# A change to a kernel

A Trainium2 kernel in raw Bass. Each change is traced through the code before it is run; then its result is given, and at the end why.

## The inputs

From the reference program:

~~~python
kernel_name = 'mk_sandwich_d2_jaxref_r8_311a29'
~~~

The reference program's inputs, by name, type and shape:

~~~text
L0_attn_x: float32 [1, 1024, 512]
L0_attn_Wq: float32 [512, 512]
L0_attn_Wkv: float32 [512, 256]
L0_attn_Wo: float32 [512, 512]
L0_attn_bo: float32 [512]
L0_ffn_gate_t: int32 [1792, 512]
L0_ffn_up_t: int32 [1792, 512]
L0_ffn_down_t: int32 [512, 1792]
L0_ffn_gate_s: float32 [1792]
L0_ffn_up_s: float32 [1792]
L0_ffn_down_s: float32 [512]
L1_ffn_gate_w: float32 [1376, 512]
L1_ffn_up_w: float32 [1376, 512]
L1_ffn_down_w: float32 [512, 1376]
L1_ffn_gate_a: float32 [16, 512]
L1_ffn_gate_b: float32 [1376, 16]
L1_ffn_up_a: float32 [16, 512]
L1_ffn_up_b: float32 [1376, 16]
L1_ffn_down_a: float32 [16, 1376]
L1_ffn_down_b: float32 [512, 16]
~~~

## The kernel

This version passes the check below. Parts that the changes do not touch are left out, as marked.

~~~python
from contextlib import ExitStack
import concourse.bass as bass
from concourse import mybir
P = 128
T, D = 1024, 512
NT, ND = T // P, D // P
H, G, HD = 32, 8, 16
REP = H // G
TERMS = ((0, 0), (0, 1), (1, 0), (1, 1), (0, 2), (2, 0))
QROWS = HD * len(TERMS)
MROWS = 3
RING = 3
LEAD = 6
UNITS = REP * (NT // 2) * 3
NEG = -1.0e30
LN_EPS = 1.0e-5
FF0, FF1, RANK = 1792, 1376, 16
N0, N1 = FF0 // P, -(-FF1 // P)
TAIL = FF1 - (N1 - 1) * P
FF1P = N1 * P
LAGS = D // 2 + 1
TOPK = 6
SENT = -3.0e38
PICKED = 3.0e38
CH, SUB = T // 2, 4
F32, F16, BF16, I32 = mybir.dt.float32, mybir.dt.float16, mybir.dt.bfloat16, mybir.dt.int32
ALU = mybir.AluOpType
ACT = mybir.ActivationFunctionType
def row_tile(pos):
    return NT - 1 - (pos - LEAD) % NT
def unit(pos, h, c):
    before = sum(REP * len(chunks(row_tile(i))) for i in range(pos))
    return before + len(chunks(row_tile(pos))) * h + c
def chunks(qt):
    if qt < NT // 2:
        return [(0, (qt + 1) * P, True)]
    return [(0, D, False), (D, (qt + 1) * P, True)]
EARLY_UNITS = REP * len(chunks(row_tile(0)))
AHEAD_UNITS = UNITS + unit(LEAD, 0, 0)
class Chain:
    def __init__(self, engine, sem, base=0):
        self.engine, self.sem, self.n = engine, sem, base
    def later(self, instruction):
        self.n = self.n + 1
        instruction.then_inc(self.sem, 1)
    def settle(self):
        self.engine.wait_ge(self.sem, self.n)
    def __call__(self, instruction):
        self.later(instruction)
        self.settle()
def build(nc, x_in, Wq, Wkv, Wo, bo, gate_t, up_t, down_t, gate_s, up_s, down_s,
          gate_w, up_w, down_w, gate_a, gate_b, up_a, up_b, down_a, down_b, dft, power, inverse, out):
    with ExitStack() as ctx:
        def sb(name, shape, dt=F32):
            return ctx.enter_context(nc.sbuf_tensor(name, shape, dt))
        def sem(name):
            return ctx.enter_context(nc.semaphore(name))
        def dram(name, shape, dt=F32):
            return nc.dram_tensor(name, shape, dt, kind="Internal").ap()
        ARENA = 202.5
        arena = sb("arena", [P, int(ARENA * 256)])
        def room(kib, shape, dt=F32):
            n = 1
            for k in shape:
                n *= k
            words = -(-n * (4 if dt in (F32, I32) else 2) // 4)
            start = int(kib * 256)
            assert start + words <= ARENA * 256
            v = arena[:, start:start + words]
            v = v if dt == F32 else v.bitcast(dt)
            names = "abcd"[:len(shape)]
            if len(shape) > 1:
                v = v.rearrange("p (" + " ".join(names) + ") -> p " + " ".join(names),
                                **{names[i]: shape[i] for i in range(len(shape))})
            return v
        x = room(0, [NT, D])
        pc = [room(16 + 4 * i, [2, T], BF16) for i in range(3)]
        res = room(28, [2, T])
        w0g = room(37, [ND, FF0], F16)
        w0u = room(51, [ND, FF0], F16)
        w0d = room(65, [N0, D], BF16)
        probs = room(80, [2, REP, T])
        qt6 = room(112, [RING, REP, T], BF16)
        kt6 = room(136, [G, T], BF16)
        ctxt = room(152, [ND, T])
        wo = room(168, [ND, D])
        osb = room(176, [T])
        recb = room(180, [T])
        ctxn = room(184, [T])
        vall = room(188, [NT, G, HD])
        junk = room(192, [REP, D], BF16)
        vcur = room(196, [NT, 32])
        strip = room(197, [D], BF16)
        wq = room(80, [ND, D])
        wkv = room(88, [ND, 2 * G * HD])
        wk = room(92, [ND, P])
        xnt = room(96, [ND, T])
        xn = room(152, [NT, D])
        prep_p = room(96, [2, 2, D])
        prep_n = room(104, [2, 4, D], F16)
        prep_dp = room(29, [FF1])
        prep_dn = [room(80, [2, FF1P], F16), room(85.5, [2, FF1P], F16)]
        prep_de = room(91, [FF1])
        prep_pw = room(96.375, [FF1])
        dft_sb = room(16, [2, ND, D], F16)
        pow_sb = room(24, [2, ND, LAGS], F16)
        inv_sb = room(28.5, [2, ND, D], F16)
        w1d = room(37, [2, N1, D], F16)
        spec = [room(101.75, [ND, CH]), room(67.25, [ND, CH])]
        sq = [room(109.75, [2, CH]), room(75.25, [2, CH])]
        w1g = room(80, [2, ND, FF1], F16)
        w1u = room(101.5, [2, ND, FF1], F16)
        xt = room(123, [2, 2, ND, CH], F16)
        y = room(139, [SUB, D])
        corr = [room(113.75, [SUB, D + 2]), room(59, [SUB, D + 2])]
        u_sb = room(147, [2, CH])
        wspec = room(152, [ND, CH])
        sqp = room(160, [2, ND, CH], F16)
        wt = room(168, [2, ND, CH], F16)
        nat = room(180.25, [SUB, 2, D], F16)
        hid = room(188.25, [2, 2, CH], F16)
        hs = room(192.25, [2, CH])
        sg = room(196.25, [2, CH])
        expc = room(176, [2, D])
        picked = room(200.25, [D + 2])
        mx = sb("mx", [P, REP, NT])
        mx2 = sb("mx2", [P, REP, NT // 2])
        mr = sb("mr", [P, REP, NT])
        m3 = sb("m3", [P, P], BF16)
        mt = sb("mt", [P, P], BF16)
        dens = sb("dens", [P, 32])
        recs = sb("recs", [P, 32])
        ident = sb("ident", [P, P])
        stats = sb("stats", [P, NT, 6])
        mv = sb("mv", [P, NT, 2])
        var = sb("var", [P, NT])
        rstd = sb("rstd", [P, NT])
        nw = sb("nw", [P, 3, NT])
        qp_d = dram("qp_d", [3, H * HD, T], BF16)
        kp_d = dram("kp_d", [3, G * HD, T], BF16)
        mt_d = dram("mt_d", [G, P, P], BF16)
        den_d = dram("den_d", [G, REP, T])
        rec_d = dram("rec_d", [G, REP, T])
        ps = ctx.enter_context(nc.psum_tensor("ps", [P, 8, 512], F32))
        def s_bank(g, u):
            if isinstance(g, int) and EARLY_UNITS <= UNITS * g + u < AHEAD_UNITS:
                return ps[:, (UNITS * g + u) % 4, :]
            return ps[:, u % 2, :]
        st_bank = lambda n: ps[:, 2 + 2 * (n % 2):4 + 2 * (n % 2), :]
        o_bank = ps[:, 6:8, :]
        o_flat = o_bank.rearrange("p b n -> p (b n)")
        x_loaded = [sem("x_loaded0"), sem("x_loaded1")]
        wkv_loaded, wq_loaded, wo_loaded = sem("wkv_loaded"), sem("wq_loaded"), sem("wo_loaded")
        ident_ready, ident_zero = sem("ident_ready"), sem("ident_zero")
        strip_ready = sem("strip_ready")
        dve_passed, pool_passed, sp_passed = sem("dve_passed"), sem("pool_passed"), sem("sp_passed")
        dve_chain, late_chain, pool_chain = sem("dve_chain"), sem("late_chain"), sem("pool_chain")
        xn_ready, xnt_psum, xnt_ready = sem("xn_ready"), sem("xnt_psum"), sem("xnt_ready")
        wk_ready = sem("wk_ready")
        proj_psum, v_psum, v_ready = sem("proj_psum"), sem("v_psum"), sem("v_ready")
        piece0, res_ready, pieces_ready = sem("piece0"), sem("res_ready"), sem("pieces_ready")
        pieces_stored = [sem("pieces_stored0"), sem("pieces_stored1")]
        kt_loaded, qt_loaded, ones_ready = sem("kt_loaded"), sem("qt_loaded"), sem("ones_ready")
        s_ready, s_taken = sem("s_ready"), sem("s_taken")
        m3_ready, mt_ready, mt_stored, m_loaded = sem("m3_ready"), sem("mt_ready"), sem("mt_stored"), sem("m_loaded")
        st_ready, p_ready, masked, pv_done, vcur_ready = sem("st_ready"), sem("p_ready"), sem("masked"), sem("pv_done"), sem("vcur_ready")
        o_taken, den_stored, den_loaded = sem("o_taken"), sem("den_stored"), sem("den_loaded")
        rec_ready, rec_stored, rec_loaded = sem("rec_ready"), sem("rec_stored"), sem("rec_loaded")
        ctx_ready, ctx_stored, ctx_stored_last = sem("ctx_ready"), sem("ctx_stored"), sem("ctx_stored_last")
        out_done = sem("out_done")
        def rsqrt(link, n):
            v, r = var[:, 0:n], rstd[:, 0:n]
            link(nc.vector.tensor_scalar(r.bitcast(I32), v.bitcast(I32), -0.5, float(0x5F3759DF), ALU.mult, ALU.add))
            for _ in range(3):
                link(nc.vector.tensor_tensor(nw[:, 0, 0:n], r, r, ALU.mult))
                link(nc.vector.scalar_tensor_tensor(out=nw[:, 1, 0:n], in0=nw[:, 0, 0:n], scalar=-0.5, in1=v,
                                                    op0=ALU.mult, op1=ALU.mult))
                link(nc.vector.scalar_tensor_tensor(out=r, in0=nw[:, 1, 0:n], scalar=1.5, in1=r,
                                                    op0=ALU.add, op1=ALU.mult))
        XS, WS, TS = 2.0 ** 10, 2.0 ** 8, 2.0 ** 10
        EXPONENT = 0x7F800000
        y_ready, y_free = sem("y_ready"), sem("y_free")
        tr_done = [sem(f"tr_done{j}") for j in range(8)]
        nat_ready = sem("nat_ready")
        rows_loaded = sem("rows_loaded")
        scales0_loaded, scales0_ready = sem("scales0_loaded"), sem("scales0_ready")
        w0_cast = [sem(f"w0_cast{i}") for i in range(3)]
        w0_loaded = [sem(f"w0_loaded{i}") for i in range(3)]
        lora_added = sem("lora_added")
        lora_clear, lora_split, lora_stacked = sem("lora_clear"), sem("lora_split"), sem("lora_stacked")
        lora_w_loaded = [sem(f"lora_w_loaded{i}") for i in range(4)]
        lora_in, lora_ready, lora_taken = sem("lora_in"), sem("lora_ready"), sem("lora_taken")
        lora_stored = [sem(f"lora_stored{i}") for i in range(4)]
        prep_loaded = [sem("prep_loaded0"), sem("prep_loaded1")]
        prep_done = sem("prep_done")
        prep_stored = [sem("prep_stored0"), sem("prep_stored1")]
        exps_ready, pw_stored, pw_loaded = sem("exps_ready"), sem("pw_stored"), sem("pw_loaded")
        prep_chain = sem("prep_chain")
        pd_loaded, pd_used, pd_done, pd_stored = sem("pd_loaded"), sem("pd_used"), sem("pd_done"), [sem("pd_stored0"), sem("pd_stored1")]
        drow_stored, drow_loaded = sem("drow_stored"), sem("drow_loaded")
        w1_loaded = [sem(f"w1_loaded{i}") for i in range(3)]
        tables_loaded, inverse_loaded = sem("tables_loaded"), sem("inverse_loaded")
        gu_ready, gu_free, sg_ready, hs_ready, hi_ready, hid_ready, down_done = (
            sem("gu_ready"), sem("gu_free"), sem("sg_ready"), sem("hs_ready"), sem("hi_ready"), sem("hid_ready"), sem("down_done"))
        f_ready, f_taken, sq_ready, sqh_ready, sqp_ready, c_ready = (
            sem("f_ready"), sem("f_taken"), sem("sq_ready"), sem("sqh_ready"), sem("sqp_ready"), sem("c_ready"))
        top_ready, e_ready = sem("top_ready"), sem("e_ready")
        wf_ready, wf_taken, prod_ready, prodh_ready, prodp_ready = (
            sem("wf_ready"), sem("wf_taken"), sem("prod_ready"), sem("prodh_ready"), sem("prodp_ready"))
        f1_ready = sem("f1_ready")
        x_done, pick_done = sem("x_done"), sem("pick_done")
        w16_d = [dram("w0g_d", [FF0, D], F16), dram("w0u_d", [FF0, D], F16), dram("w0d_d", [D, FF0], BF16)]
        lora_d = dram("lora_d", [2, FF1, D])
        lorad_d = dram("lorad_d", [D, FF1])
        w1n_d = dram("w1n_d", [4, FF1, D], F16)
        w1dn_d = dram("w1dn_d", [2, D, FF1P], F16)
        pw_d = dram("pw_d", [FF1P])
        drow_d = dram("drow_d", [D])
        row_b = sb("row_b", [P, D], F32)
        sc0 = sb("sc0", [P, 4, N0])
        ex0 = sb("ex0", [P, 4, N0])
        e1 = sb("e1", [P, 2, N1])
        ie1 = sb("ie1", [P, 2, 1])
        gs1 = sb("gs1", [P, N1])
        r1 = sb("r1", [P, N1])
        pw1 = sb("pw1", [P, N1])
        f1 = sb("f1", [P, ND])
        top = sb("top", [P, 8])
        ntop = sb("ntop", [P, 2])
        etop = sb("etop", [P, 8])
        wsum = sb("wsum", [P, 8])
        rsum = sb("rsum", [P, 8])
        notdc = sb("notdc", [P, 1])
        NB = 2 * N1 + ND
        A_AT = (0, D, 2 * D)
        NA = 2 * D + FF1
        lora_a = room(112, [NA])
        lora_ares = room(122, [NA])
        lora_ap = room(37, [3, NA], BF16)
        lora_at = room(51.5, [NA], BF16)
        lora_bs = room(56.5, [NB, P], BF16)
        lora_bt = room(63, [NB, P], BF16)
        lora_b = room(69.5, [NB, RANK])
        lora_bres = room(71.25, [NB, RANK])
        lora_out = room(176, [4, D])
        lora_w = room(152, [4, D])
        lora_jobs = [(m, n, 0) for m in range(2) for n in range(N1)] + [(2, n, j) for n in range(ND) for j in range(4)]
        AT0 = {"rows": 5, "correlate": 7, "lags": 8, "spectrum": 13}
        AT1 = {"spectrum": 4, "pieces": 5, "back": 6}
        def bank(stage, c, i):
            if c and stage == "correlate":
                return 4 + i
            n = 2 * N0 + AT1.get(stage, 0) if c else N0 + AT0.get(stage, N0)
            return (2 * (n % 2) + i) % 4
        def height(m, n):
            return TAIL if m < 2 and n == N1 - 1 else P
        def sp_early(sp):
            sp.dma_start(sc0[:, 0, :], gate_s.rearrange("(n p) -> p n", p=P), allow_slow_non_contiguous=True).then_inc(scales0_loaded, 16)
            sp.dma_start(sc0[:, 1, :], up_s.rearrange("(n p) -> p n", p=P), allow_slow_non_contiguous=True).then_inc(scales0_loaded, 16)
            sp.dma_start(row_b[:, :], bo.rearrange("(a d) -> a d", a=1).broadcast_to([P, D])).then_inc(rows_loaded, 16)
        def sp_lora(sp):
            full = (N1 - 1) * P
            for m, b in enumerate((gate_b, up_b)):
                sp.dma_start(lora_b[:, m * N1:(m + 1) * N1 - 1, :], b[0:full, :].rearrange("(n p) r -> p n r", p=P)).then_inc(lora_in, 16)
                sp.dma_start(lora_b[0:TAIL, (m + 1) * N1 - 1, :], b[full:FF1, :]).then_inc(lora_in, 16)
            sp.dma_start(lora_b[:, 2 * N1:NB, :], down_b.rearrange("(n p) r -> p n r", p=P)).then_inc(lora_in, 16)
            for at, a in zip(A_AT, (gate_a, up_a, down_a)):
                sp.dma_start(lora_a[0:RANK, at:at + a.shape[1]], a).then_inc(lora_in, 16)
        def sp_lora_stack(sp):
            sp.wait_ge(lora_split, 1)
            sp.dma_start_transpose(lora_bt[:, :, :], lora_bs.rearrange("p n c -> p (n c)")).then_inc(lora_stacked, 16)
            for t, (_, piece) in enumerate(TERMS):
                sp.dma_start(lora_at[RANK * t:RANK * (t + 1), :], lora_ap[0:RANK, piece, :]).then_inc(lora_stacked, 16)
        def lora_tile(w, m, n, j):
            if m < 2:
                return w[m][n * P:n * P + height(m, n), :]
            return w[2][n * P:(n + 1) * P, j * (FF1 // 4):(j + 1) * (FF1 // 4)]
        def sp_weights0(sp, i):
            sp.wait_ge(w0_cast[i], 16)
            sp.dma_start_transpose((w0g, w0u, w0d)[i], w16_d[i]).then_inc(w0_loaded[i], 16)
        def transposes(sp, use, dst):
            for i in range(SUB):
                sp.wait_ge(nat_ready, SUB * use + i + 1)
                sp.dma_start_transpose(dst.rearrange("p i c n -> p (i c) n")[:, :, i * P:(i + 1) * P],
                                       nat[:, i, :, :].rearrange("p i d -> p (i d)")).then_inc(tr_done[use], 16)
        def prep_load(sp, ht, b, h):
            sp.dma_start(prep_p[0:h, b, :, :], lora_d[:, bass.ds(ht * P, h), :].rearrange("m p d -> p m d")).then_inc(prep_loaded[b], 16)
        def prep_store(sp, ht, b, h):
            sp.wait_ge(prep_done, 2 * (ht + 1))
            sp.dma_start(w1n_d[:, bass.ds(ht * P, h), :].rearrange("i p d -> p i d"), prep_n[0:h, b, :, :]).then_inc(prep_stored[b], 16)
        def down_load(sp, o):
            if o > 0:
                sp.wait_ge(pd_used, o)
            sp.dma_start(prep_dp, lorad_d[o * P:(o + 1) * P, :]).then_inc(pd_loaded, 16)
        def down_store(sp, o):
            sp.wait_ge(pd_done, o + 1)
            sp.dma_start(w1dn_d[:, o * P:(o + 1) * P, :].rearrange("i p n -> p i n"), prep_dn[o % 2]).then_inc(pd_stored[o % 2], 16)
        def sp_rest(sp):
            all_lora_stored(sp)
            for ht in range(2):
                prep_load(sp, ht, ht, P)
            for c in range(2):
                transposes(sp, c, xt[:, c])
            sp.wait_ge(y_free, 4 * 2)
            sp.dma_start(row_b[:, :], down_s.rearrange("(a d) -> a d", a=1).broadcast_to([P, D])).then_inc(rows_loaded, 16)
            with sp.Fori(0, (N1 - 3) // 2) as pair:
                for b in range(2):
                    prep_store(sp, 2 * pair + b, b, P)
                    prep_load(sp, 2 * pair + b + 2, b, P)
            prep_store(sp, N1 - 3, 0, P)
            prep_load(sp, N1 - 1, 0, TAIL)
            prep_store(sp, N1 - 2, 1, P)
            prep_store(sp, N1 - 1, 0, TAIL)
            sp.wait_ge(exps_ready, 1)
            sp.dma_start(pw_d.rearrange("(n p) -> p n", p=P), pw1[:, :], allow_slow_non_contiguous=True).then_inc(pw_stored, 16)
            down_load(sp, 0)
            sp.dma_start(dft_sb, dft.rearrange("i (c p) n -> p i c n", p=P)).then_inc(tables_loaded, 16)
            sp.dma_start(pow_sb, power.rearrange("i (c p) n -> p i c n", p=P)).then_inc(tables_loaded, 16)
            sp.wait_ge(pw_stored, 16)
            sp.dma_start(prep_pw[:, :], pw_d[0:FF1].rearrange("(a n) -> a n", a=1).broadcast_to([P, FF1])).then_inc(pw_loaded, 16)
            transposes(sp, 2, xt[:, 0])
            for o in range(2):
                down_load(sp, o + 1)
                down_store(sp, o)
            transposes(sp, 3, wt)
            down_load(sp, 3)
            for o in range(2, ND):
                down_store(sp, o)
            sp.wait_ge(pd_used, ND)
            sp.dma_start(inv_sb, inverse.rearrange("i (c p) n -> p i c n", p=P)).then_inc(inverse_loaded, 16)
            sp.wait_ge(f1_ready, 1)
            sp.dma_start(drow_d.rearrange("(n p) -> p n", p=P), f1[:, :], allow_slow_non_contiguous=True).then_inc(drow_stored, 16)
            for b in range(2):
                sp.wait_ge(pd_stored[b], 16 * ND // 2)
            sp.wait_ge(prep_stored[0], 16 * (N1 // 2 + 1))
            sp.wait_ge(prep_stored[1], 16 * (N1 // 2))
            for piece in range(2):
                sp.dma_start_transpose(w1g[:, piece], w1n_d[piece]).then_inc(w1_loaded[0], 16)
            sp.wait_ge(prodp_ready, 4)
            for piece in range(2):
                sp.dma_start_transpose(w1u[:, piece], w1n_d[2 + piece]).then_inc(w1_loaded[1], 16)
            transposes(sp, 4, xt[:, 1])
            sp.wait_ge(gu_ready, 2 * N0)
            for piece in range(2):
                sp.dma_start_transpose(w1d[:, piece], w1dn_d[piece]).then_inc(w1_loaded[2], 16)
            transposes(sp, 5, xt[:, 0])
            sp.wait_ge(y_free, 4 * 5)
            sp.wait_ge(drow_stored, 16)
            sp.dma_start(row_b[:, :], drow_d.rearrange("(a d) -> a d", a=1).broadcast_to([P, D])).then_inc(drow_loaded, 16)
            transposes(sp, 6, wt)
            transposes(sp, 7, xt[:, 1])
            for c in range(2):
                sp.wait_ge(x_done, c + 1)
                sp.dma_start(out[0].rearrange("(t p) d -> p t d", p=P)[:, SUB * c:SUB * (c + 1), :],
                             x[:, SUB * c:SUB * (c + 1), :]).then_inc(out_done, 16)
            sp.wait_ge(out_done, 32)
        def norm_add(dve, link, q, k, c, take, use):
            for i in range(SUB):
                dve.wait_ge(y_ready, SUB * q + i + 1)
                take(i).then_inc(y_free, 1)
                dve.wait_ge(y_free, SUB * k + i + 1)
                link.later(nc.vector.bn_stats(stats[:, i, :], y[:, i, :]))
            xc = x[:, SUB * c:SUB * (c + 1), :]
            def moments():
                link.settle()
                for i in range(SUB):
                    link.later(nc.vector.bn_aggr(mv[:, i, :], stats[:, i, :]))
                link.settle()
                link(nc.vector.tensor_scalar(var[:, 0:SUB], mv[:, 0:SUB, 1], LN_EPS, None, ALU.add))
                rsqrt(link, SUB)
            moments()
            for i in range(SUB):
                link.later(nc.vector.tensor_scalar(y[:, i, :], y[:, i, :], mv[:, i, 0:1], rstd[:, i:i + 1],
                                                   ALU.subtract, ALU.mult))
            link.settle()
            if use is None:
                nc.vector.tensor_tensor(xc, xc, y, ALU.add).then_inc(x_done, 1)
                dve.wait_ge(x_done, c + 1)
                return
            link(nc.vector.tensor_tensor(xc, xc, y, ALU.add))
            for i in range(SUB):
                link.later(nc.vector.bn_stats(stats[:, i, :], xc[:, i, :]))
            moments()
            link(nc.vector.tensor_scalar(rstd[:, 0:SUB], rstd[:, 0:SUB], XS, None, ALU.mult))
            for i in range(SUB):
                link.later(nc.vector.tensor_scalar(y[:, i, :], xc[:, i, :], mv[:, i, 0:1], rstd[:, i:i + 1],
                                                   ALU.subtract, ALU.mult))
            link.settle()
            pieces(dve, link, use, y)
        def pieces(dve, link, use, v):
            if use > 0:
                dve.wait_ge(tr_done[use - 1], 16 * SUB)
            for i in range(SUB):
                link.later(nc.vector.tensor_copy(nat[:, i, 0, :], v[:, i, :]))
            link.settle()
            for i in range(SUB):
                nc.vector.tensor_tensor(nat[:, i, 1, :], v[:, i, :], nat[:, i, 0, :], ALU.subtract).then_inc(nat_ready, 1)
            dve.wait_ge(nat_ready, SUB * (use + 1))
        def exponent(link, to, of, least):
            link(nc.vector.tensor_scalar(to.bitcast(I32), of.bitcast(I32), EXPONENT, None, ALU.bitwise_and))
            link(nc.vector.tensor_scalar(to, to, least, None, ALU.max))
        def inverse_of(link, to, of, shift):
            link(nc.vector.tensor_scalar(to.bitcast(I32), of.bitcast(I32), -1.0, float((254 + shift) << 23), ALU.mult, ALU.add))
        def lora_pieces(dve, link):
            dve.wait_ge(lora_in, 16 * 8)
            b, r, p = lora_b[:, :, :], lora_bres[:, :, :], lora_bs.rearrange("p n (s r) -> p n s r", r=RANK)
            slots = [[t for t in range(len(TERMS)) if TERMS[t][0] == piece] for piece in range(3)]
            a, ar = lora_a[0:RANK, :], lora_ares[0:RANK, :]
            ap = [lora_ap[0:RANK, i, :] for i in range(3)]
            link.later(nc.vector.tensor_copy(p[:, :, slots[0][0], :], b))
            link(nc.vector.tensor_copy(ap[0], a))
            link.later(nc.vector.tensor_tensor(r, b, p[:, :, slots[0][0], :], ALU.subtract))
            link(nc.vector.tensor_tensor(ar, a, ap[0], ALU.subtract))
            link.later(nc.vector.tensor_copy(p[:, :, slots[1][0], :], r))
            link(nc.vector.tensor_copy(ap[1], ar))
            link.later(nc.vector.tensor_tensor(p[:, :, slots[2][0], :], r, p[:, :, slots[1][0], :], ALU.subtract))
            for piece in range(2):
                for t in slots[piece][1:]:
                    link.later(nc.vector.tensor_copy(p[:, :, t, :], p[:, :, slots[piece][0], :]))
            link.settle()
            nc.vector.tensor_tensor(ap[2], ar, ap[1], ALU.subtract).then_inc(lora_split, 1)
        def scales0(dve, link):
            dve.wait_ge(scales0_loaded, 32)
            exponent(link, ex0[:, 0, :], sc0[:, 0, :], 2.0 ** -40)
            exponent(link, ex0[:, 1, :], sc0[:, 1, :], 2.0 ** -40)
            inverse_of(link, ex0[:, 2, :], ex0[:, 0, :], 0)
            inverse_of(link, ex0[:, 3, :], ex0[:, 1, :], 0)
            link(nc.vector.tensor_scalar(sc0[:, 2, :], sc0[:, 0, :], 1.0 / XS, None, ALU.mult))
            link(nc.vector.tensor_tensor(sc0[:, 3, :], sc0[:, 1, :], ex0[:, 2, :], ALU.mult))
            link(nc.vector.tensor_scalar(sc0[:, 3, :], sc0[:, 3, :], 1.0 / (32 * XS), None, ALU.mult))
            link(nc.vector.tensor_tensor(sc0[:, 3, :], sc0[:, 3, :], ex0[:, 3, :], ALU.mult))
            link(nc.vector.tensor_tensor(ex0[:, 0, :], ex0[:, 0, :], ex0[:, 1, :], ALU.mult))
            link(nc.vector.tensor_scalar(ex0[:, 0, :], ex0[:, 0, :], 32.0, None, ALU.mult))
            dve.wait_ge(w0_loaded[2], 16)
            for ht in range(N0):
                nc.vector.tensor_scalar(w0d[:, ht, :], w0d[:, ht, :], ex0[:, 0, ht:ht + 1], None, ALU.mult).then_inc(scales0_ready, 1)
        def prepare_hidden(dve, link):
            link(nc.vector.memset(e1[:, :, :], 1.0))
            def tile(ht, b, h, use):
                chain = Chain(dve, prep_chain, PREP_LINKS * ht)
                p, e = prep_p[0:h, b, :, :], e1[0:h, :, bass.ds(ht, 1)]
                dve.wait_ge(prep_loaded[b], 16 * (use + 1))
                chain(nc.vector.tensor_reduce(e, p, mybir.AxisListType.X, ALU.max, apply_absolute_value=True))
                exponent(chain, e, e, 2.0 ** -60)
                inverse_of(chain, ie1[0:h, :, :], e, 8)
                if not isinstance(use, int) or use > 0:
                    dve.wait_ge(prep_stored[b], 16 * use)
                for m in range(2):
# ... lines 449 to 465 left out
        PREP_LINKS = 6
# ... lines 467 to 480 left out
        def scaled_pieces(dve, link, v, e, ie, high, low, done, stored):
            link(nc.vector.tensor_reduce(e, v, mybir.AxisListType.X, ALU.max, apply_absolute_value=True))
            exponent(link, e, e, 2.0 ** -60)
            inverse_of(link, ie, e, 8)
            if stored:
                dve.wait_ge(*stored)
            link(nc.vector.tensor_scalar(high, v, ie, None, ALU.mult))
            nc.vector.scalar_tensor_tensor(out=low, in0=v, scalar=ie, in1=high, op0=ALU.mult, op1=ALU.subtract).then_inc(done, 1)
        def correlations(dve, link, c, i):
            dve.wait_ge(c_ready, SUB * c + i + 1)
            cr, p = corr[c][:, i, :], ps[:, bank("correlate", c, i), :]
            link(nc.vector.tensor_scalar(cr[:, 0:LAGS], p[:, 0:LAGS], 2.0 ** -14, None, ALU.mult))
            nc.vector.tensor_scalar(cr[:, LAGS:D], p[:, D - LAGS:0:-1], 2.0 ** -14, None, ALU.mult).then_inc(y_free, 1)
            dve.wait_ge(y_free, SUB * (3, 6)[c] + i + 1)
# ... lines 495 to 508 left out
        def softmax_sums(dve, link, c):
            r = rsum[:, SUB * c:SUB * (c + 1)]
            dve.wait_ge(e_ready, SUB * (c + 1))
            link(nc.vector.reciprocal(r, wsum[:, SUB * c:SUB * (c + 1)]))
            link(nc.vector.tensor_scalar(r, r, 2.0 ** -22, None, ALU.mult))
# ... lines 514 to 540 left out
            def add_bias(i):
                return nc.vector.tensor_tensor(y[:, i, :], ps[:, 4 + i, :], row_b[:, :], ALU.add)
            def by_row_scale(i):
                return nc.vector.tensor_tensor(y[:, i, :], ps[:, 4 + i, :], row_b[:, :], ALU.mult)
# ... lines 545 to 552 left out
            def weights(c, use):
                link(nc.vector.memset(corr[c][:, :, D:D + 2], SENT))
                for i in range(SUB):
                    correlations(dve, link, c, i)
                for i in range(SUB):
                    top_lags(dve, link, c, i)
                pieces(dve, link, use, y)
                softmax_sums(dve, link, c)
            def rolled(c, k, use):
                norm_add(dve, link, 4 + c, k, c,
                         lambda i: nc.vector.tensor_scalar(y[:, i, :], ps[:, bank("back", c, i), :], rsum[:, SUB * c + i:SUB * c + i + 1],
                                                           None, ALU.mult), use)
# ... lines 565 to 575 left out
        def lora_bank(k):
            return 6 + k % 2 if k < LORA_LATE[0] else 4 + (k - LORA_LATE[0]) % 4
        def lora_load(act, k):
            src = lora_tile((gate_w, up_w, down_w), *lora_jobs[k])
            act.dma_start(lora_w[0:src.shape[0], k % 4, 0:src.shape[1]], src).then_inc(lora_w_loaded[k % 4], 16)
        def lora_store(act, k):
            act.wait_ge(lora_added, k + 1)
            dst = lora_tile((lora_d[0], lora_d[1], lorad_d), *lora_jobs[k])
            act.dma_start(dst, lora_out[0:dst.shape[0], k % 4, 0:dst.shape[1]]).then_inc(lora_stored[k % 4], 16)
            if k + 4 < len(lora_jobs):
                lora_load(act, k + 4)
        def lora_take(act, k):
            m, n, _ = lora_jobs[k]
            h, w = (height(m, n), D) if m < 2 else (P, FF1 // 4)
            act.wait_ge(lora_ready, k + 1)
            if k >= 4:
                act.wait_ge(lora_stored[k % 4], 16 * (k // 4))
            nc.scalar.copy(lora_out[0:h, k % 4, 0:w], ps[0:h, lora_bank(k), 0:w]).then_inc(lora_taken, 1)
            if k >= 2:
                lora_store(act, k - 2)
        LORA_IN = {j: range(4 * (j - 2), 4 * (j - 1)) for j in range(2, 1 + ND)}
        LORA_LATE = range(LORA_IN[ND][-1] + 1, len(lora_jobs))
        def all_lora_stored(engine):
            for k in range(4):
                engine.wait_ge(lora_stored[k], 16 * len(lora_jobs[k::4]))
        def spectrum(act, c, ft):
            k = 4 * c + ft
            act.wait_ge(f_ready, k + 1)
            nc.scalar.activation(spec[c][:, ft, :], ps[:, bank("rows", c, ft), :], ACT.Copy, scale=1.0 / (XS * TS)).then_inc(f_taken, 1)
            if k >= 2:
                act.wait_ge(sqp_ready, k - 1)
            nc.scalar.activation(sq[c][:, k % 2, :], ps[:, bank("rows", c, ft), :], ACT.Square, scale=1.0 / (4 * XS * TS)).then_inc(sq_ready, 1)
            if c:
                act.wait_ge(y_ready, 5 * SUB)
            act.wait_ge(sq_ready, k + 1)
            nc.scalar.copy(sqp[:, 0, ft, :], sq[c][:, k % 2, :]).then_inc(sqh_ready, 1)
        def lag_terms(act, c, i):
            k = SUB * c + i
            act.wait_ge(top_ready, k + 1)
            nc.scalar.activation(etop[:, 0:TOPK], top[:, 0:TOPK], ACT.Exp, bias=ntop[:, 0:1],
                                 accum_out=wsum[:, k:k + 1]).then_inc(act_chain, 1)
            act.wait_ge(act_chain, k + 1)
            if k >= 2:
                act.wait_ge(pick_done, k - 1)
            nc.scalar.activation(expc[:, i % 2, :], corr[c][:, i, 0:D], ACT.Exp, bias=ntop[:, 0:1]).then_inc(e_ready, 1)
        act_chain = sem("act_chain")
        def act_rest(act):
            act.wait_ge(scales0_ready, 1)
            act_ffn(act, 0, N0, lambda ht: sc0[:, 2, ht], lambda ht: sc0[:, 3, ht], P, 0, 2)
            def rows_spectrum(c):
                for ft in range(ND):
                    spectrum(act, c, ft)
            def first_spectrum():
                act.wait_ge(prep_stored[0], 16 * (N1 // 2 + 1))
                act.wait_ge(prep_stored[1], 16 * (N1 // 2))
                rows_spectrum(0)
            act_ffn(act, N0, N0, lambda ht: sc0[:, 2, ht], lambda ht: sc0[:, 3, ht], P, 1, 3,
                    {AT0["rows"]: first_spectrum, AT0["spectrum"]: lambda: weight_spectrum(act, 0),
                     **{AT0["lags"] + i: lambda i=i: lag_terms(act, 0, i) for i in range(SUB)}})
            product_high(act, 0)
            rows_spectrum(1)
            act_ffn(act, 2 * N0, N1, lambda ht: gs1[:, ht], lambda ht: r1[:, ht], TAIL, 2, 5,
                    {0: lambda: [lag_terms(act, 1, i) for i in range(SUB)], AT1["spectrum"]: lambda: weight_spectrum(act, 1),
                     AT1["pieces"]: lambda: product_high(act, 1)})
            act_ffn(act, 2 * N0 + N1, N1, lambda ht: gs1[:, ht], lambda ht: r1[:, ht], TAIL, 3, 7)
        def weight_spectrum(act, c):
            for ft in range(ND):
                act.wait_ge(wf_ready, 4 * c + ft + 1)
                if c:
                    act.wait_ge(prod_ready, 4)
                nc.scalar.activation(wspec[:, ft, :], ps[:, bank("spectrum", c, ft), :], ACT.Copy, scale=16.0 / TS).then_inc(wf_taken, 1)
        def product_high(act, c):
            act.wait_ge(c_ready, SUB * (c + 1))
            for k in range(4):
                act.wait_ge(prod_ready, 4 * c + k + 1)
                ft = (k // 2) + 2 * (k % 2)
                nc.scalar.copy(sqp[:, 0, ft, :], prod[c][k]).then_inc(prodh_ready, 1)
        def looped(engine, start, end, body):
            if end - start > 1:
                with engine.Fori(start, end) as ht:
                    body(ht)
            elif end > start:
                body(start)
        def all_tiles(engine, tiles, steps, inserts, first):
            start = first
            for at in sorted(inserts):
                if first <= at < tiles:
                    looped(engine, start, at, steps)
                    inserts[at]()
                    start = at
            looped(engine, start, tiles - 1, steps)
        def act_ffn(act, base, tiles, gate_scale, up_scale, tail, before, q, inserts={}):
            def tile(ht, h, first):
                n = base + ht
                b = n % 2
                act.wait_ge(gu_ready, n + 1)
                if not first or base > 0:
                    act.wait_ge(hs_ready, n - 1)
                gsc, usc = gate_scale(bass.ds(ht, 1)), up_scale(bass.ds(ht, 1))
                nc.scalar.activation(sg[0:h, b, :], ps[0:h, 2 * b, :], ACT.Silu, scale=gsc[0:h, :]).then_inc(sg_ready, 1)
                nc.scalar.activation(u_sb[0:h, b, :], ps[0:h, 2 * b + 1, :], ACT.Copy, scale=usc[0:h, :]).then_inc(gu_free, 1)
            def high(ht, h, first):
                n = base + ht
                act.wait_ge(hs_ready, n + 1)
                if not first:
                    act.wait_ge(down_done, n - 1 - before)
                elif before:
                    act.wait_ge(y_ready, SUB * q)
                nc.scalar.copy(hid[0:h, 0, n % 2, :], hs[0:h, n % 2, :]).then_inc(hi_ready, 1)
            def steps(ht):
                tile(ht, P, False)
                high(ht - 1, P, False)
# ... lines 688 to 698 left out
        def pool_lora(pool):
            for k, (m, n, j) in enumerate(lora_jobs):
                h, w = (height(m, n), D) if m < 2 else (P, FF1 // 4)
                pool.wait_ge(lora_taken, k + 1)
                pool.wait_ge(lora_w_loaded[k % 4], 16 * (k // 4 + 1))
                nc.gpsimd.tensor_tensor(lora_out[0:h, k % 4, 0:w], lora_out[0:h, k % 4, 0:w], lora_w[0:h, k % 4, 0:w],
                                        ALU.add).then_inc(lora_added, 1)
        def pool_rest(pool):
            pool_ffn(pool, 0, N0, P)
            pool_ffn(pool, N0, N0, P, {AT0["rows"]: lambda: power_low(pool, 0)})
            product_low(pool, 0)
            power_low(pool, 1)
            pool_ffn(pool, 2 * N0, N1, TAIL, {AT1["pieces"]: lambda: product_low(pool, 1)})
            pool_ffn(pool, 2 * N0 + N1, N1, TAIL)
        def power_low(pool, c):
            for ft in range(ND):
                pool.wait_ge(sqh_ready, 4 * c + ft + 1)
                nc.gpsimd.tensor_tensor(sqp[:, 1, ft, :], sq[c][:, ft % 2, :], sqp[:, 0, ft, :], ALU.subtract).then_inc(sqp_ready, 1)
        def product_low(pool, c):
            for k in range(4):
                pool.wait_ge(prodh_ready, 4 * c + k + 1)
                ft = (k // 2) + 2 * (k % 2)
                nc.gpsimd.tensor_tensor(sqp[:, 1, ft, :], prod[c][k], sqp[:, 0, ft, :], ALU.subtract).then_inc(prodp_ready, 1)
        def pool_ffn(pool, base, tiles, tail, inserts={}):
            def product(ht, h, first):
                n = base + ht
                pool.wait_ge(gu_free, n + 1)
                pool.wait_ge(sg_ready, n + 1)
                if not first or base > 0:
                    pool.wait_ge(hid_ready, n - 1)
                    pool.wait_ge(hi_ready, n - 1)
                nc.gpsimd.tensor_tensor(hs[0:h, n % 2, :], sg[0:h, n % 2, :], u_sb[0:h, n % 2, :], ALU.mult).then_inc(hs_ready, 1)
            def low(ht, h, first):
                n = base + ht
                pool.wait_ge(hi_ready, n + 1)
                nc.gpsimd.tensor_tensor(hid[0:h, 1, n % 2, :], hs[0:h, n % 2, :], hid[0:h, 0, n % 2, :], ALU.subtract).then_inc(hid_ready, 1)
# ... lines 735 to 739 left out
            def steps(ht):
                product(ht, P, False)
                low(ht - 1, P, False)
# ... lines 743 to 746 left out
        TWO = ((0, 0), (0, 1))
        THREE = ((0, 0), (0, 1), (1, 0))
        def lora_job(pe, k, m, n, j):
            if k < LORA_LATE[0]:
                if k >= 2:
                    pe.wait_ge(lora_taken, k - 1)
            elif k >= LORA_LATE[2]:
                pe.wait_ge(lora_taken, max(LORA_LATE[0], k - 3))
            h, w = (height(m, n), D) if m < 2 else (P, FF1 // 4)
            nc.tensor.matmul(ps[0:h, lora_bank(k), 0:w], lora_bt[0:QROWS, m * N1 + n, 0:h],
                             lora_at[0:QROWS, A_AT[m] + j * w:A_AT[m] + (j + 1) * w], start=True, stop=True).then_inc(lora_ready, 1)
        def pe_rest(pe):
# ... lines 759 to 761 left out
            def out_rows(c, i, chunks_of_ctx):
                for kt in chunks_of_ctx:
                    last = nc.tensor.matmul(ps[:, 4 + i, :], ctxt[:, kt, (SUB * c + i) * P:(SUB * c + i + 1) * P], wo[:, kt, :],
                                            start=kt == 0, stop=kt == ND - 1)
                return last
# ... lines 767 to 779 left out
            def banks_free(n):
                pe.wait_ge(gu_free, n)
                pe.wait_ge(sg_ready, n)
            def rows_spectrum(c, free):
                pe.wait_ge(tr_done[(2, 4)[c]], 16 * SUB)
                for ft in range(ND):
                    free(ft)
                    product(pe, ps[:, bank("rows", c, ft), :], lambda w, kt: dft_sb[:, w, kt, ft * P:(ft + 1) * P],
                            lambda r, kt: xt[:, c, r, kt, :], f_ready)
            def correlate(c, free):
                pe.wait_ge(sqp_ready, 4 * (c + 1))
                for i in range(SUB):
                    free(i)
                    product(pe, ps[:, bank("correlate", c, i), 0:LAGS], lambda w, kt: sqp[:, w, kt, i * P:(i + 1) * P],
                            lambda r, kt: pow_sb[:, r, kt, :], c_ready)
            def weight_spectra(c, free):
                pe.wait_ge(tr_done[(3, 6)[c]], 16 * SUB)
                for ft in range(ND):
                    free(ft)
                    product(pe, ps[:, bank("spectrum", c, ft), :], lambda w, kt: dft_sb[:, w, kt, ft * P:(ft + 1) * P],
                            lambda r, kt: wt[:, r, kt, :], wf_ready)
            def back(c, free):
                pe.wait_ge(prodp_ready, 4 * (c + 1))
                for i in range(SUB):
                    free(i)
                    product(pe, ps[:, bank("back", c, i), :], lambda w, kt: sqp[:, w, kt, i * P:(i + 1) * P],
                            lambda r, kt: inv_sb[:, r, kt, :], y_ready)
            def stages(base, c, at):
                run = {}
                for ht, stage, taken, n in at:
                    def free(i, ht=ht):
                        if i % 2 == 0:
                            banks_free(base + ht - 1 + i // 2)
                    def before(stage=stage, free=free, taken=taken, n=n):
                        stage(c, free)
                        pe.wait_ge(taken, n - 2)
                    run.setdefault(ht, []).append(before)
                    run.setdefault(ht + 1, []).insert(0, lambda taken=taken, n=n: pe.wait_ge(taken, n))
                return {ht: lambda fs=fs: [f() for f in fs] for ht, fs in run.items()}
# ... lines 819 to 822 left out
            pe_ffn(pe, N0, N0, P, 1, 3, lambda p: w0g, lambda p: w0u, lambda p: w0d, TWO, ((0, 0), (1, 0)),
                   stages(N0, 0, ((AT0["rows"], rows_spectrum, sq_ready, 4), (AT0["correlate"], correlate, y_free, 4 * SUB),
                                  (AT0["spectrum"], weight_spectra, wf_taken, 4))))
            banks_free(2 * N0)
            pe.wait_ge(inverse_loaded, 16)
            pe.wait_ge(wf_taken, 4)
            back(0, lambda i: None)
            rows_spectrum(1, lambda ft: pe.wait_ge(y_free, 5 * SUB + ft + 1))
            correlate(1, lambda i: pe.wait_ge(y_free, 4 * SUB + i + 1))
            for m in range(3):
                pe.wait_ge(w1_loaded[m], 32)
            pe.wait_ge(tr_done[5], 16 * SUB)
            w1 = lambda p: w1g[:, p], lambda p: w1u[:, p], lambda p: w1d[:, p]
            pe_ffn(pe, 2 * N0, N1, TAIL, 0, 7, *w1, THREE, ((0, 0), (1, 0), (0, 1)),
                   stages(2 * N0, 1, ((AT1["spectrum"], weight_spectra, wf_taken, 8), (AT1["back"], back, y_free, 8 * SUB))))
            pe.wait_ge(tr_done[7], 16 * SUB)
            pe_ffn(pe, 2 * N0 + N1, N1, TAIL, 1, 9, *w1, THREE, ((0, 0), (1, 0), (0, 1)))
        def product(pe, to, lhs, rhs, ready):
            for kt in range(ND):
                for w, r in THREE:
                    last = nc.tensor.matmul(to, lhs(w, kt), rhs(r, kt), start=(kt, w, r) == (0, 0, 0),
                                            stop=(kt, w, r) == (ND - 1, 1, 0))
            last.then_inc(ready, 1)
        def pe_ffn(pe, base, tiles, tail, c, k, gate, up, down, terms, down_terms, inserts={}):
            def hidden(ht, h, first):
                n = base + ht
                if not first or base > 0:
                    pe.wait_ge(gu_free, n - 1)
                    pe.wait_ge(sg_ready, n - 1)
                for o, w in ((0, gate), (1, up)):
                    for kt in range(ND):
                        for t in terms:
                            last = nc.tensor.matmul(ps[0:h, 2 * (n % 2) + o, :], w(t[0])[:, kt, bass.ds(ht * P, h)],
                                                    xt[:, c, t[1], kt, :], start=(kt, t) == (0, terms[0]),
                                                    stop=(kt, t) == (ND - 1, terms[-1]))
                last.then_inc(gu_ready, 1)
# ... lines 859 to 875 left out
            def steps(ht):
                hidden(ht, P, False)
                out_of(ht - 2, P, False, False)
# ... lines 879 to 884 left out
        def for_groups(eng, body):
            body(eng, 0, 0)
            with eng.Fori(1, G - 2) as g:
                body(eng, g, 1)
            body(eng, G - 2, G - 2)
            body(eng, G - 1, G - 1)
        HOPS = (("den", 0), ("den", 1), ("max", 0), ("den", 2), ("max", 1), ("den", 3), ("max", 2))
        RECIPROCAL_STEP, NORM_STEP, OUT_STEP = 2, 4, (0, 1)
        def load_q(sp, g):
            for s, (qp, _) in enumerate(TERMS):
                src = qp_d[qp].rearrange("(g h d) t -> g d h t", g=G, h=REP)
                sp.dma_start(qt6[HD * s:HD * (s + 1), g % RING, :, :], src[g]).then_inc(qt_loaded, 16)
# ... lines 897 to 923 left out
        def ctx_store(sp, g, upper, stored=None):
            sp.wait_ge(ctx_ready, g + 1)
            for h in range(REP):
                at = REP * HD * upper + HD * h
                sp.dma_start(ctxt[at:at + HD, g - ND * upper, :], ctxn[32 * h:32 * h + HD, :]).then_inc(stored or ctx_stored, 16)
# ... lines 929 to 946 left out
        def normalise(pool, g):
            pool.wait_ge(rec_loaded, 16 * REP * (g + 1))
            if not isinstance(g, int) or g > 0:
                pool.wait_ge(ctx_stored, 16 * REP * g)
            nc.gpsimd.tensor_tensor(ctxn[:, :], osb[:, :], recb[:, :], ALU.mult).then_inc(ctx_ready, 1)
# ... lines 952 to 999 left out
        def ahead(g, kt, shape):
            n = NT + kt + LEAD
            if shape + n // NT >= G:
                return None
            return g + n // NT, n % NT
        def reciprocals(dve, g):
            dve.wait_ge(den_loaded, 16 * (g + 1))
            if not isinstance(g, int) or g > 0:
                dve.wait_ge(rec_stored, 16 * g)
            nc.vector.reciprocal(recs[:, :], dens[:, :]).then_inc(rec_ready, 1)
        def dve_group(dve, g, shape):
            for kt in range(NT):
                to = ahead(g, kt, shape)
                if to:
                    row_max(dve, *to, False)
                    if to[1] == NT - 1:
                        max_pieces(dve, to[0])
                if kt == RECIPROCAL_STEP and shape > 0:
                    reciprocals(dve, g - 1)
        def take_o(act, g):
            act.wait_ge(pv_done, NT * (g + 1))
            if not isinstance(g, int) or g > 0:
                act.wait_ge(ctx_ready, g)
            nc.scalar.copy(osb[:, :], o_flat).then_inc(o_taken, 1)
        def act_group(act, g, shape):
            for kt in range(NT):
                for h in range(REP):
                    n = 32 * g + 4 * kt + h
                    act.wait_ge(st_ready, n + 1)
                    if h == 0 and (kt >= 2 or shape > 0):
                        act.wait_ge(pv_done, NT * g + kt - 1)
                    nc.scalar.activation(probs[:, kt % 2, h, kt * P:T],
                                         st_bank(h).rearrange("p b n -> p (b n)")[:, kt * P:T],
                                         ACT.Exp, scale=HD ** -0.5).then_inc(p_ready, 1)
                    if (kt, h) == OUT_STEP and shape > 0:
                        take_o(act, g - 1)
# ... lines 1036 to 1050 left out
        def scores_t(pe, g, kt, h, b, shape):
            n = 4 * kt + h
            if b == kt // 4 and (shape > 0 or n >= 2):
                pe.wait_ge(p_ready, 32 * g + n - 1)
            q0, q1 = max(kt * P, b * 512), (b + 1) * 512
            last = nc.tensor.matmul(st_bank(h)[:, b, q0 - b * 512:512], kt6[0:QROWS + MROWS, g, kt * P:(kt + 1) * P],
                                    qt6[0:QROWS + MROWS, g % RING, h, q0:q1], start=True, stop=True)
            if b == 1:
                last.then_inc(st_ready, 1)
        def row_ranges(kt):
            return [(max(q, kt * P), q + 2 * P) for q in range(T - 2 * P, kt * P - 2 * P, -2 * P)]
# ... lines 1062 to 1094 left out
        SUM_SLOTS = ((2,), (3, 4, 6, 7), (3, 4, 6, 7), (3, 5, 7), (1, 2, 3), (2, 3), (2, 3), (2,))
# ... lines 1096 to 1163 left out
        def _(dve):
# ... lines 1165 to 1197 left out
            max_pieces(dve, 0)
            for pos in range(LEAD):
                row_max(dve, 1, pos, False)
            for_groups(dve, dve_group)
# ... lines 1202 to 1236 left out
        def _(pe):
# ... lines 1238 to 1246 left out
            def project(j, weights, between):
                for half in range(2):
                    for c in range(ND):
                        last = nc.tensor.matmul(ps[:, 2 + 2 * (j % 2) + half, :], weights(c), xnt[:, c, half * 512:(half + 1) * 512],
                                                start=c == 0, stop=c == ND - 1)
                        if (half, c) == (1, ND - 1):
                            last.then_inc(proj_psum, 1)
                        between(half * ND + c)
            early = [(g, pos, h, c) for g, last_pos in ((0, NT), (1, LEAD)) for pos in range(last_pos)
                     for h in range(REP) for c in range(len(chunks(row_tile(pos))))]
            def early_scores():
                g, *rest = early.pop(0)
                scores(pe, g, *rest, g == 0)
# ... lines 1260 to 1275 left out
                def between(i):
                    if j in LORA_IN and i < len(LORA_IN[j]):
                        lora_job(pe, LORA_IN[j][i], *lora_jobs[LORA_IN[j][i]])
                    if j == ND:
                        early_scores()
# ... lines 1281 to 1298 left out
    def angle(a, b):
        return 2 * np.pi * (np.outer(a, b) % D) / D
    def in_pieces(a):
        high = a.astype(np.float16)
        return np.stack([high, (a - high).astype(np.float16)])
# ... lines 1304 to 1311 left out
_INS = ["L0_attn_x", "L0_attn_Wq", "L0_attn_Wkv", "L0_attn_Wo", "L0_attn_bo",
# ... lines 1313 to 1315 left out
_OUTS = [((1, T, D), "float32")]
def kernel(**inputs):
# ... lines 1318 to 1323 left out
    def give(name, a):
        arrays[name] = a
        args.append(nc.dram_tensor(name, a.shape, _mybir.dt.from_np(a.dtype), kind="ExternalInput").ap())
# ... lines 1327 to 1330 left out
    for i, (shape, dtype) in enumerate(_OUTS):
        args.append(nc.dram_tensor(f"out_{i}_dram", shape, _mybir.dt.from_np(_np.dtype(dtype)), kind="ExternalOutput").ap())
# ... lines 1333 to 1336 left out
~~~

## The check

Each version is built for the chip and then run in the instruction-level simulator with its race detector on. The run must end, and the outputs must be finite and agree with the reference within bounds. A version can fail by a data race, a semaphore race, a deadlock, NaN or inf, wrong values, a read of memory that it has not written, or a refusal by the build. The simulator fills memory that was never written with NaN and refuses most reads of bytes that still belong to an earlier tile.

## Change 1, to the kernel above

~~~diff
--- before.py
+++ after.py
@@ -10,7 +10,7 @@
 QROWS = HD * len(TERMS)
 MROWS = 3
 RING = 3
-LEAD = 6
+LEAD = 8
 UNITS = REP * (NT // 2) * 3
 NEG = -1.0e30
 LN_EPS = 1.0e-5
~~~

### Trace

1. The only hunk sets `LEAD` from 6 to 8. It alters `row_tile`, `unit`, `EARLY_UNITS`, `AHEAD_UNITS`, the PE `early` list, `ahead`, `s_bank`, and the DVE prologue `for pos in range(LEAD)`. The memories touched include PSUM banks 0-3, `mx`, `m3`, `mt`, `mt_d` and the `qt6` ring. The semaphores are `s_ready`, `s_taken`, `m3_ready`, `mt_ready`, `mt_stored` and `m_loaded`.

2. Row order. `row_tile(pos)` was `7 - (pos - 6) % 8`, so positions 0 to 7 gave tiles 5, 4, 3, 2, 1, 0, 7, 6. With 8 it gives 7, 6, 5, 4, 3, 2, 1, 0. This is still a permutation of the eight tiles, and each `row_tile` stays within `chunks`. No tile is lost or repeated by this function.

3. Unit numbers. `UNITS` is 4 * 4 * 3 = 48. `EARLY_UNITS` is 4 * len(chunks(row_tile(0))): tile 5 before and tile 7 now, two chunks each, so 8 both times. That matches the eight `between` calls at `j == ND`. `unit(LEAD, 0, 0)` was (2+2+1+1+1+1)*4 = 32 and is now 12*4 = 48. `AHEAD_UNITS` goes from 80 to 96. The `early` list has 48 + 48 = 96 entries, against 80, so the constant and the list agree.

4. Banks. Does the four-bank rotation collide with anything? Units 8 to 95 use `(UNITS * g + u) % 4`, banks 0 to 3. The last ones, 94 and 95, use banks 2 and 3, which `st_bank(0)` takes in group 0. Before, units 78 and 79 also ended in banks 2 and 3. The wait that protects the handover lies in the omitted lines. This stays unsettled.

5. `ahead`, by hand. Old n = 14 + kt: kt 0 and 1 gave (g+1, 6) and (g+1, 7), and kt 2 to 7 gave (g+2, 0) to (g+2, 5). New n = 16 + kt, so n // 8 is 2 for every kt from 0 to 7, giving (g+2, kt). The bound `shape + n // NT >= G` has these results:
   - g = 0, shape 0: target group 2.
   - Loop g = 1..5, shape 1: target groups 3 to 7.
   - g = 6 and g = 7: None.

   Row maxima are therefore made for group 0, for group 1 (the prologue's eight positions) and for groups 2 to 7. All row maxima are covered.

6. Who turns the maxima into pieces? The printed calls are `max_pieces(dve, 0)` ahead of the prologue loop, and in `dve_group` the line `if to[1] == NT - 1: max_pieces(dve, to[0])`. In the old version group 0 at kt = 1 had to = (1, 7), so `max_pieces(dve, 1)` ran there. In the new version group 0 reaches position 7 only at kt = 7, with to = (2, 7), so it calls `max_pieces(dve, 2)`. The prologue is `for pos in range(LEAD): row_max(dve, 1, pos, False)` and goes straight to `for_groups`, with no call after position 7 of group 1. The calls are now for groups 0, 2, 3, 4, 5, 6, 7: seven instead of eight.

7. Could another call supply group 1? The old version reached it through `dve_group`, and a second call elsewhere would have doubled group 1 there. The lines between `max_pieces(dve, 0)` and `for_groups` are printed and hold none. Group 1 is skipped.

8. Consequence on semaphores. The max pieces travel through `m3_ready`, `mt_ready`, `mt_stored` and `m_loaded` into the three `MROWS` rows beside the `qt6` rows, through the three "max" hops per group. The bodies of `max_pieces` and `maxima_hop` are omitted, so exact targets cannot be quoted. The printed hand-offs count per group, as in `den_loaded, 16 * (g + 1)` and `ctx_ready, g + 1`. On that form eight groups of consumers need a total that seven producers cannot reach. Group 1's hop either waits for an increment that only group 2's pieces give, or those pieces themselves wait for group 1's store. In the first case group 7 is left one short; in the second the cycle closes in group 0.

9. Buffer side. `mx` has one copy. The prologue finishes group 1 in it and group 0 then overwrites it with group 2's maxima. So group 1's maxima are lost even if every count were met. This is lost data rather than an evident race.

10. `qt6` ring. At group g it must hold g, g+1 and g+2, which are three distinct slots mod 3. The new first use of g+2 comes at kt = 0 instead of kt = 2, while slot (g-1) % 3 is freed only after group g-1's `scores_t`. The load's place in `sp_group` is omitted. A tighter or circular wait is possible here too.

11. Ranking. The missing `max_pieces` for group 1 follows from printed lines on every schedule. With per-group counting it should starve the maxima hand-off, and PE, ACT and SP then stop. Possible alternatives are a race around banks or ring slots, or wrong values if the counts somehow pass. The forecast is a hang.

Verdict before the run: it deadlocks (chance of passing: 3 in 100).

### Result

The version deadlocked.

~~~text
DeadlockException: Deadlock detected!
simulate(): machine quiescent with 5 timeline(s) still parked — deadlock:
  Core 0: DVE waits for an instruction of its own.
  The program has branches, so an instruction said to be still to come may never run.
  Core 0: DVE is stuck at I-1975 (EventSemaphore, just before kernel.py:993): max_chain (Sem230) is 5 and must be >= 9. DVE I-1976 (TensorScalarPtr, kernel.py:993) would add 1, but comes 1 instruction after this wait, on the same engine; 6 more instructions would add to it.
  Core 0: PE is stuck at I-9215 (FusedRegOps): m_loaded (Sem134) is 16 and must be >= 32. SP I-141 (DMACopy, kernel.py:907) would add 16, but comes 3 instructions after I-136, where SP is stuck; 3 more instructions would add to it.
  Core 0: ACT is stuck at I-9171 (FusedRegOps, just before kernel.py:1031): st_ready (Sem135) is 32 and must be >= 33. PE I-5627 (Matmult, kernel.py:1056) would add 1, but comes 12 instructions after I-9215, where PE is stuck; 95 more instructions would add to it.
  Core 0: PL is stuck at I-738 (EventSemaphore, just before kernel.py:957): p_ready (Sem136) is 32 and must be >= 36. ACT I-3830 (Activation, kernel.py:1031) would add 1, but comes 1 instruction after I-9171, where ACT is stuck; 95 more instructions would add to it.
  Core 0: SP is stuck at I-136 (EventSemaphore, just before kernel.py:901): m3_ready (Sem131) is 1 and must be >= 2. DVE I-1982 (TensorTensor, kernel.py:997) would add 1, but comes 4 instructions after I-1975, where DVE is stuck; 1 more instruction would add to it.
~~~

## Trying a fix

Steps 6 and 7 found it: DVE waits in group 2's `max_pieces` with `max_chain` at 5, needing 9, one group's likely four links short; SP's `m3_ready` stays at 1, needing 2. Group 1 needs its own call after its eighth row maximum, before `for_groups`.

~~~diff
--- before.py
+++ after.py
@@ -1199,4 +1199,5 @@
             for pos in range(LEAD):
                 row_max(dve, 1, pos, False)
+            max_pieces(dve, 1)
             for_groups(dve, dve_group)
             reciprocals(dve, G - 1)
~~~

The eight calls then run for groups 0 to 7 in order, and group 1's maxima are consumed before group 2 overwrites `mx`. The chain and `m3_ready` should reach 9 and 2. The remaining risk is step 10: group g's first step now needs the queries of g+2, and the left-out place of `load_q` may close a cycle or expose a ring race. PE already finished group 0's transposed scores, which speaks for the early banks. Chance of passing: 60 in 100.

The patched version failed with a semaphore race.

~~~text
SemaphoreRace: SP (I-141) increments semaphore 134:m_loaded from 16 to 32 and is not ordered after PE (I-5295)'s wait for it >= 16, which can be met by SP (I-127) (incremented it to 16) and also by this update: on hardware the wait may pass after either.
~~~

### A second try, on top of the first

The first fault is gone; another that it hid now shows. `m_loaded` counts 16 per group. SP's second increment, 16 to 32, is group 1's, while PE's wait for 16 is group 0's. Before change 1, group 1's pieces followed rows 6 and 7, which PE scored during group 0, likely after that wait. With `LEAD` at 8 all of group 1's rows are scored earlier, so nothing orders SP after PE's wait. A repair can supply that order. PE's first `st_ready` increment comes from a `scores_t` matmul that reads the `MROWS` rows, so it likely follows the wait. Waiting for it before group 1's pieces orders `m3_ready` and SP's copy. In later groups `take_o`, which follows that group's `st_ready`, likely gives SP the order through the first "den" hop; group 0 has no such hop.

~~~diff
--- before.py
+++ after.py
@@ -1199,4 +1199,5 @@
             for pos in range(LEAD):
                 row_max(dve, 1, pos, False)
+            dve.wait_ge(st_ready, 1)
             max_pieces(dve, 1)
             for_groups(dve, dve_group)
~~~

SP's second load then follows DVE's pieces, which follow PE's matmul and its `m_loaded` wait. All 96 early units are taken by then, so PE should reach one `st_ready` without DVE, unless the left-out loop places several group 2 scores first. Further `st_ready` increments come from PE in order and are safe. What remains is the same kind of race on `qt_loaded` or in the `qt6` ring, whose lines are left out. Chance of passing: 62 in 100.

The patched version passed the check.

The patched version passes at `LEAD = 8`, so the added call and the wait cure both faults in the check; it was not run on a chip. Where PE's wait for `m_loaded` stands, and why later groups stay ordered, still rests on guesses at left-out lines. The patch gives up making group 1's pieces before PE's first `st_ready` increment. SP's second copy could wait instead, but its lines are left out.

## Why change 1 failed

The code asks for one `max_pieces` per group after its position 7. Before the change `ahead` gave (1, 7) in group 0 at kt = 1, so `dve_group` closed group 1. Once `LEAD` equals `NT` the prologue completes group 1 and has to close it itself. A chip would hang too: the Trainium skill's page on debugging hangs names unsatisfiable semaphore waits as a cause.

The second fault falls under the rule for a wait for at least a count. An increment that the wait did not count is safe when it is ordered after the wait, or after the increments that the wait counted. Group 1's copy was ordered after neither. Both copies come from SP, but one DMA's completion does not follow another's merely because SP issued it later. Before the change the pieces likely stood behind scores that PE issued after its wait, which gave the first kind of order.

The trace in hindsight. The forecast of a hang was right. Steps 5 to 7 decided it: positions run by hand, then seven calls of `max_pieces` instead of eight.

Step 8 is false where it says "In the first case group 7 is left one short". SP does wait for group 1's `m3_ready`, but DVE is already parked on `max_chain`, in what is likely group 2's pieces. Neither branch named that self-wait, and step 1's list of semaphores lacks `max_chain`, which no printed line names.

Step 9's loss of group 1's maxima in `mx` is absent from the patched version, where the pieces are made before group 2's maxima begin. Steps 4 and 10 left the banks and the `qt6` ring open; the patched version passes at `LEAD = 8`, so the check finds no fault in either. What the trace did not see is the race on `m_loaded` behind the hang: step 11 looked for races only around banks or ring slots.

To carry over. When a change alters how far a pipeline's prologue runs ahead, run the index function for the first group and check that the closing action fires once for every group, also for the one the prologue now completes by itself. Then check that this earlier action's semaphore increments still come after the waits that they could otherwise meet, or after the increments that those waits count.
